# A change to a kernel

A Trainium2 kernel in raw Bass. Each change is traced through the code before it is run; then its result is given, and at the end why.

## The inputs

From the reference program:

~~~python
kernel_name = 'mk_gnn_preln_d2_gnn_r64_707eb5'
~~~

The reference program's inputs, by name, type and shape:

~~~text
x: float32 [100000, 32]
src: int32 [50000]
dst: int32 [50000]
edge_attr_2: float32 [50000, 2]
L0_gnn_weight: float32 [9, 32, 32]
L0_gnn_root_w: float32 [32, 32]
L0_gnn_root_b: float32 [32]
L1_gnn_W_gat: float32 [32, 256]
L1_gnn_att_src: float32 [8, 32]
L1_gnn_att_dst: float32 [8, 32]
L1_gnn_bias_gat: float32 [32]
L1_gnn_w1: float32 [32, 128]
L1_gnn_b1: float32 [128]
L1_gnn_w2: float32 [128, 32]
L1_gnn_b2: float32 [32]
L1_gnn_g1: float32 [32]
L1_gnn_be1: float32 [32]
L1_gnn_g2: float32 [32]
L1_gnn_be2: float32 [32]
~~~

## The kernel

This version passes the check below. Parts that the changes do not touch are left out, as marked.

~~~python
import concourse.bass as bass
from concourse import mybir
from concourse.alu_op_type import AluOpType as ALU
from contextlib import ExitStack
F32 = mybir.dt.float32
I32 = mybir.dt.int32
ACT = mybir.ActivationFunctionType
AX = mybir.AxisListType
N, E, F, H, HID, KS = 100000, 50000, 32, 8, 128, 9
P = 125
TN = N // P
NB, NJ, CE = 5, 5, 16
SE = NJ * CE
TE = NB * SE
NC = NB * NJ
CN = TN // NC
W = CE * F
G = CE // 4
GF = 4 * F
WT = G * P
EPS = 1e-5
SLOPE = 0.2
DMAS = 16 * CE
N_BOOT = 6 * 4 + 2 + 2 + 2 + 4
HALVES = 2 * NJ
UNIT_AT = (0, 1, 3, 4, 6, 7, 9)
UNIT_AT_D = (0, 1, 2)
NU, ND = len(UNIT_AT), len(UNIT_AT_D)
SLOTS = NU + ND
assert NB * SLOTS * CE == TN and SLOTS == 2 * NJ
CREDIT = 4
class Uses:
    def __init__(self, depth=1):
        self.depth, self.base, self.n = depth, 0, 0
    def next(self):
        self.at = self.base + self.n
        self.room = self.at + CREDIT - min(self.n, self.depth - 1)
        bank = self.n % self.depth
        self.n += 1
        return self.at, bank
    def loop(self, b, per):
        self.first = self.base + self.n
        self.base, self.n = self.first + b * per, 0
    def end(self, times, per):
        assert self.n == per, (self.n, per)
        self.base, self.n = self.first + times * per, 0
    def restart(self):
        self.base, self.n = self.base + self.n, 0
DIFF_T = (0, 3, 0, 3, 0)
NORMED = (2, 0)
HE = (0, 3, 4, 0, 3)
B_USES = dict(t=3 * NU + 5 * NJ, c=3 * NU + 4 * NJ, f=4 * NU, n=3 * NU + 2 * NJ)
D_USES = dict(t=2 * NJ + 3 * ND, c=2 * NJ + 3 * ND, f=4 * ND, n=NJ + 3 * ND)
def node_stages(starts, waves, w):
    at = {}
    for stage, lag in (("n3", 2), ("n2", 1), ("n1", 0)):
        for u, start in enumerate(starts):
            if (start + lag) % waves == w:
                at[stage] = (u, start + lag >= waves)
    return at
def turn(h, first=False, last=False):
    at = node_stages(UNIT_AT, HALVES, h)
    for stage, lag in ((("e3", 1), ("e1", 0)) if h % 2 == 0 else (("e4", 1), ("e2", 0))):
        at[stage] = ((h // 2 - lag) % NJ, h // 2 < lag)
    return {stage: (n, back) for stage, (n, back) in at.items() if not (first and back or last and not back)}
def gnn_program(nc, x, src, dst, edge_attr, w0, root_w, root_b, w_gat, att_src, att_dst, bias_gat,
                w1, b1, w2, b2, g1, be1, g2, be2, out):
    x1_table = nc.dram_tensor("x1_table", [N, F], F32, kind="Internal").ap()
    x1_plain = nc.dram_tensor("x1_plain", [P, TN * F], F32, kind="Internal").ap()
    x1_dst = nc.dram_tensor("x1_dst", [NC, P, W], F32, kind="Internal").ap()
    base_dst = nc.dram_tensor("base_dst", [NC, P, W], F32, kind="Internal").ap()
    x_rows = x.rearrange("(p t) f -> p (t f)", p=P)
    x1_rows = x1_table[0:N, :].rearrange("(p t) f -> p (t f)", p=P)
    out_rows = out.rearrange("(p t) f -> p (t f)", p=P)
    edge_slots = lambda a: a.rearrange("(b p s) -> p b s", b=NB, p=P)
    with ExitStack() as ctx:
        sb = lambda name, shape, dt=F32: ctx.enter_context(nc.sbuf_tensor(name, shape, dt))
        ps = lambda name: ctx.enter_context(nc.psum_tensor(name, [128, 512], F32))
        sem = lambda name: ctx.enter_context(nc.semaphore(name))
        region1 = sb("region1", [128, TE * F])
        region2 = sb("region2", [128, TE * F])
        msgs = diff = region1
        beta = region2[:, 0:H * TE]
        self_logit = region2[:, H * TE:2 * H * TE]
        denom = region2[:, 2 * H * TE:3 * H * TE]
        masked = region2[:, 3 * H * TE:4 * H * TE]
        weighted = region2[:, 3 * H * TE:3 * H * TE + 2048]
        flat2 = lambda at, n: region2[:, 2 * H * TE + at * W:2 * H * TE + (at + n) * W].rearrange("p (k w) -> p k w", w=W)
        rows_out, base_out, spare = flat2(0, NJ), flat2(NJ, 2), flat2(NJ + 2, 3)
        basis = region2[:, 0:TE * KS]
        products = region2[:, TE * KS:TE * KS + 2 * KS * GF]
        w0_bd = region2[:, 5904:5904 + KS * GF]
        attr = region1[:, 0:800]
        hats = region1[:, 800:3200]
# ... lines 95 to 97 left out
        row_i = region1[0:1, 6500:6500 + 2 * NB * P].bitcast(I32)
        dst_i = region1[:, 7800:7800 + TE].bitcast(I32)
        dst_f = region1[:, 8200:8200 + TE]
        att = region1[:, 8600:8600 + 2 * H * F].rearrange("p (k c) -> p k c", k=2)
        gat = region1[:, 9200:9200 + H * F]
        ring = sb("ring", [128, NJ, W])
        index = sb("index", [128, NJ, CE], I32)
        index_out = sb("index_out", [128, NJ, CE], I32)
        nodes = sb("nodes", [128, NJ, 2 * W])
        xT = sb("xT", [128, 3, WT]); hT = sb("hT", [128, 5, WT])
        sq = sb("sq", [128, 4, W]); hrow = sb("hrow", [128, 4, W])
        var = sb("var", [128, 5, CE]); std = sb("std", [128, 5, CE]); rstd = sb("rstd", [128, 5, CE])
        hid = sb("hid", [128, 4, WT])
        stage = sb("stage", [128, W])
        ident = sb("ident", [128, 128]); ident_bias = sb("ident_bias", [128, 128]); center = sb("center", [128, GF])
        root_bd = sb("root_bd", [128, GF])
        gat_bd = sb("gat_bd", [128, H * GF])
        base_bd = sb("base_bd", [128, GF])
        att_vec = sb("att_vec", [128, 2 * H])
        att_bd = sb("att_bd", [128, 4, 2 * H]); src_bd = sb("src_bd", [128, 4, H])
# ... lines 118 to 121 left out
        g2_b = sb("g2_b", [128, F]); be2_b = sb("be2_b", [128, F])
        cont = sb("cont", [128, TE]); cont_next = sb("cont_next", [128, TE])
        head = sb("head", [128, TE]); tail = sb("tail", [128, TE])
        degree = sb("degree", [128, TE])
        scatter_to = sb("scatter_to", [128, TE], I32)
        row_cont = sb("row_cont", [33, NB * P]); row_pass = sb("row_pass", [33, NB * P])
        row_pass_back = sb("row_pass_back", [33, NB * P])
        tails = sb("tails", [128, 2 * NB * (F + 1)]); tails_row = sb("tails_row", [33, 1 + P])
        carry_in = sb("carry_in", [33, P]); carry_row = sb("carry_row", [128, P]); carry_last = sb("carry_last", [33, 1])
        carry = sb("carry", [128, 2 * NB * (F + 1)])
        next_i = sb("next_i", [128, NB], I32)
        a_ends, a_in = region2[0:F + 1, 0:1 + 2 * NB * P], region2[0:F + 1, 1280:1280 + NB * P]
        a_carry = region2[0:F + 1, 1920:1920 + NB * P], region2[0:F + 1, 2560:2560 + NB * P]
        flat = nodes[0:H, :, :].rearrange("p j w -> p (j w)")
        s_ends, s_in, s_carry = flat[:, 0:1 + 2 * NB * P], (flat[:, 1280:1280 + NB * P], flat[:, 1920:1920 + NB * P]), \
            (flat[:, 2560:2560 + NB * P], flat[:, 3200:3200 + NB * P])
        T = [ps(f"T{i}") for i in range(2)]
        C = [ps(f"C{i}") for i in range(2)]
        V = [ps(f"V{i}") for i in range(4)]
        VE = [V[0], V[1], C[1], T[1]]
        edges_in = sem("edges_in"); ends_in = sem("ends_in")
        boot_dma = sem("boot_dma"); boot_pool = sem("boot_pool"); boot_dve = sem("boot_dve")
        boot_pe = sem("boot_pe"); boot_act = sem("boot_act")
        ring_dma = [sem(f"ring_dma{j}") for j in range(NJ)]
        index_in = [sem(f"index_in{j}") for j in range(NJ)]
        ring_used = sem("ring_used")
        ring_filled = sem("ring_filled")
        nodes_in = [sem(f"nodes_in{j}") for j in range(NJ)]
        nodes_ready = sem("nodes_ready")
        base_ready = sem("base_ready")
        rows_used = sem("rows_used")
        nodes_out = [sem(f"nodes_out{j}") for j in range(NJ)]
        unit_in = [sem(f"unit_in{k}") for k in range(SLOTS)]
        unit_out = [sem(f"unit_out{k}") for k in range(SLOTS)]
        unit_done = sem("unit_done")
        x1_ready = sem("x1_ready")
# ... lines 158 to 177 left out
        normed = lambda k: unit(hrow, k) if k < 4 else unit(spare, 1)
        summed = unit(spare, 2)
        place = lambda k: nodes[0:P, k // 2, k % 2 * W:(k % 2 + 1) * W]
        BOOT = 0
        @block.sync
        def _(sp):
            n = [0]
            def load(to, frm, done=None, **kw):
                sp.dma_start(to, frm, **kw).then_inc(done or boot_dma, 16)
                n[0] += done is None
            def index_load(of, b, j, done):
                if done is not None:
                    sp.wait_ge(ring_dma[j], done)
                rows = of.rearrange("(b p j s) -> b p j s", b=NB, p=P, j=NJ)
                sp.dma_start(index[0:P, j, :], rows[b, :, j, :] if isinstance(b, int) else rows[bass.ds(b, 1), :, j, :]).then_inc(index_in[j], 16)
            for j in range(NJ):
                index_load(src, 0, j, None)
            load(dst_i[0:P, :].rearrange("p (b s) -> p b s", b=NB), edge_slots(dst), edges_in)
            load(attr[0:P, :].rearrange("p (b s) -> p b s", b=NB), edge_attr.rearrange("(b p s) a -> p b (s a)", b=NB, p=P), edges_in)
            for j in range(NJ):
                sp.dma_start(nodes[0:P, j, :], x_rows[:, j * 2 * W:(j + 1) * 2 * W]).then_inc(nodes_in[j], 16)
            sp.wait_ge(boot_dve, 1)
            ends = dst.rearrange("(c s) -> s c", s=SE)
            load(row_i[0:1, 0:NB * P], ends[0:1, :], ends_in, allow_slow_non_contiguous=True)
            load(row_i[0:1, NB * P:2 * NB * P], ends[SE - 1:SE, :], ends_in, allow_slow_non_contiguous=True)
            first = ends[0, :].rearrange("(b p) -> p b", b=NB)
            load(next_i[0:P - 1, :], first[1:P, :], ends_in, allow_slow_non_contiguous=True)
            load(next_i[P - 1:P, 0:NB - 1], first[0:1, 1:NB], ends_in, allow_slow_non_contiguous=True)
            sp.wait_ge(boot_pool, 3)
            for t in range(4):
                q = slice(t * F, (t + 1) * F)
                load(w0_bd[q, :].rearrange("f (k t o) -> f k t o", k=KS, t=4)[:, :, t, :], w0.rearrange("k f o -> f k o"))
                load(root_bd[q, q], root_w)
                load(gat[q, :], w_gat)
                load(w1_q[q, t, :], w1)
                load(cols[q, 1:2], g1.rearrange("(f a) -> f a", a=1))
                load(cols[q, 2:3], be1.rearrange("(f a) -> f a", a=1))
            load(cols[:, 0:1], b1.rearrange("(f a) -> f a", a=1))
            load(w2_c[:, :], w2)
            for k, v in enumerate((att_src, att_dst)):
                load(att[:, k, :], v.rearrange("(a h) f -> a (h f)", a=1).to_broadcast([128, H * F]))
            for k, v in enumerate((g2, be2)):
                load((g2_b, be2_b)[k][0:P, :], v.rearrange("(a f) -> a f", a=1).to_broadcast([P, F]))
            for k, v in enumerate((bias_gat, b2)):
                load(bias_row[0:1, k, 0:F], v.rearrange("(a f) -> a f", a=1))
            load(nodes[P:P + 1, :, :].rearrange("a j (s f) -> a (j s) f", f=F),
                 root_b.rearrange("(a b f) -> a b f", a=1, b=1).to_broadcast([1, NJ * 2 * CE, F]))
            load(ring[P:P + 1, :, :].rearrange("a j (s f) -> a (j s) f", f=F),
                 root_b.rearrange("(a b f) -> a b f", a=1, b=1).to_broadcast([1, NJ * CE, F]))
            assert n[0] == N_BOOT, n[0]
            def a_chunk(b, j, more):
                c = b * NJ + j
                index_load(src if more else dst, b + 1 if more else 0, j, (b + 1) * DMAS)
                sp.wait_ge(nodes_ready, c + 1)
                for to in (x1_rows, x1_plain):
                    sp.dma_start(to[:, bass.ds(c * 2 * W, 2 * W)], nodes[0:P, j, :]).then_inc(nodes_out[j], 16)
                if more:
                    sp.wait_ge(nodes_out[j], (b + 1) * 32)
                    sp.dma_start(nodes[0:P, j, :], x_rows[:, bass.ds((c + NJ) * 2 * W, 2 * W)]).then_inc(nodes_in[j], 16)
            sp.wait_ge(boot_dve, 2)
            with sp.Fori(0, NB - 1) as b:
                for j in range(NJ):
                    a_chunk(b, j, True)
            for j in range(NJ):
                a_chunk(NB - 1, j, False)
            def unit_load(u, k):
                sp.dma_start(place(k), x1_plain[:, bass.ds(u * W, W)]).then_inc(unit_in[k], 16)
            def unit_store(u, k, count):
                sp.wait_ge(unit_done, count)
                sp.dma_start(out_rows[:, bass.ds(u * W, W)], place(k)).then_inc(unit_out[k], 16)
# ... lines 248 to 253 left out
            def b_turn(b, h, at, more):
# ... lines 255 to 264 left out
                if "e2" in at:
                    j = at["e2"][0]
                    sp.wait_ge(x1_ready, b * NJ + j + 1)
                    sp.dma_start(x1_dst[bass.ds(b * NJ + j, 1), :, :].rearrange("a p w -> (a p) w"), unit(rows_out, j)).then_inc(x1_saved[j], 16)
                if "e4" in at:
                    j, back = at["e4"]
# ... lines 271 to 278 left out
            for h in range(HALVES):
                b_turn(NB - 1, h, turn(h), False)
            for h in range(2):
                b_turn(NB, h, turn(h, last=True), False)
            def d_turn(b, w, more):
                if more:
                    index_load(src, b + 1, w, (2 * NB + b + 1) * DMAS)
                at = node_stages(UNIT_AT_D, NJ, w)
                if "n3" in at:
                    u, k = at["n3"][0], NU + at["n3"][0]
                    unit_store(NB * NU + b * ND + u, k, NB * NU + b * ND + u + 1)
                    if more:
                        sp.wait_ge(unit_out[k], (b + 1) * 16)
                        unit_load(NB * NU + (b + 1) * ND + u, k)
# ... lines 293 to 295 left out
            for w in range(NJ):
                d_turn(NB - 1, w, False)
            def e_load(c, j):
                sp.dma_start(nodes[0:P, j, 0:W], x1_dst[bass.ds(c, 1), :, :].rearrange("a p w -> (a p) w")).then_inc(nodes_in[j], 16)
                sp.dma_start(nodes[0:P, j, W:2 * W], base_dst[bass.ds(c, 1), :, :].rearrange("a p w -> (a p) w")).then_inc(nodes_in[j], 16)
# ... lines 301 to 313 left out
            for j in range(NJ):
                sp.wait_ge(ring_dma[j], 4 * NB * DMAS)
        @block.gpsimd
        def _(pool):
            pool.memset(ident[:, :], 0.0).then_inc(boot_pe, 1)
            pool.memset(w0_bd[:, :], 0.0).then_inc(boot_pool, 1)
            pool.memset(root_bd[:, :], 0.0).then_inc(boot_pool, 1)
            pool.memset(w1_q[:, :, :], 0.0).then_inc(boot_pool, 1)
            pool.wait_ge(boot_pe, 1)
            pool.affine_select(out=ident[:, :], in_=ident[:, :], compare_op=ALU.not_equal, fill=1.0, base=0,
                               pattern=[[-1, 128]], channel_multiplier=1).then_inc(boot_pool, 1)
            pool.wait_ge(boot_pool, 4)
            pool.affine_select(out=ident_bias[:, :], in_=ident[:, :], compare_op=ALU.is_gt, fill=1.0, base=P,
                               pattern=[[0, 128]], channel_multiplier=-1).then_inc(boot_pool, 1)
            pool.iota(scatter_to[:, :], pattern=[[P * SE, NB], [1, SE]], base=N, channel_multiplier=SE).then_inc(boot_pool, 1)
            last_row = pool.to_reg(N - 1)
            def gather(table, j):
                pool.sem_inc(cleared, 1)
                for s in range(CE):
                    pool.indirect_dma_start(
                        out=ring[0:P, j, s * F:(s + 1) * F], out_offset=None, in_=table,
                        in_offset=bass.IndirectOffsetOnAxis(ap=index[0:P, j, s:s + 1], axis=0)).then_inc(ring_dma[j], 16)
            def gather_phase(table, phase, used):
                with pool.Fori(0, NB) as b:
                    for j in range(NJ):
                        pool.wait_ge(index_in[j], 16 * NB * phase + 16 * (b + 1))
                        pool.wait_ge(ring_used, NC * used + b * NJ + j + 1)
                        gather(table, j)
            gather_phase(x[:, :], 0, 0)
            def gather_dst(b, j):
                pool.wait_ge(index_in[j], 16 * NB + 16 * (b + 1))
                pool.wait_ge(ring_used, NC + b * NJ + j + 1)
                gather(x[:, :], j)
            def scatter_x1(c, j):
                pool.wait_ge(x1_ready, c + 1)
                pool.sem_inc(cleared, 1)
                for s in range(CE):
                    pool.indirect_dma_start(
                        out=x1_table[:, :], out_offset=bass.IndirectOffsetOnAxis(ap=index_out[0:P, j, s:s + 1], axis=0),
                        in_=rows_out[0:P, j, s * F:(s + 1) * F], in_offset=None,
                        bounds_check=last_row, oob_is_err=False).then_inc(rows_landed[j], 16)
            for j in range(NJ):
                gather_dst(0, j)
            for j in range(NJ):
                pool.wait_ge(nodes_out[j], NB * 32)
            with pool.Fori(0, NB - 1) as b:
                for j in range(NJ):
                    scatter_x1(b * NJ + j, j)
                    gather_dst(b + 1, j)
            for j in range(NJ):
                scatter_x1((NB - 1) * NJ + j, j)
            for j in range(NJ):
                pool.wait_ge(rows_landed[j], NB * DMAS)
            gather_phase(x1_table[0:N, :], 2, 2)
            for k in range(SLOTS):
                pool.wait_ge(unit_out[k], 16 * NB)
            with pool.Fori(0, NB) as b:
                for j in range(NJ):
                    pool.wait_ge(ring_filled, b * NJ + j + 1)
                    pool.sem_inc(cleared, 1)
                    for s in range(CE):
                        pool.indirect_dma_start(
                            out=out[:, :], out_offset=bass.IndirectOffsetOnAxis(ap=index_out[0:P, j, s:s + 1], axis=0),
                            in_=ring[0:P, j, s * F:(s + 1) * F], in_offset=None,
                            bounds_check=last_row, oob_is_err=False).then_inc(ring_dma[j], 16)
        @block.tensor
        def _(pe):
            tq, cq, vq, fq = Uses(2), Uses(2), Uses(4), Uses(4)
            mm = nc.tensor.matmul
            pe.sem_inc(ring_used, NJ)
            def transpose(rows, then=None):
                at, bank = tq.next()
                pe.wait_ge(t_done, tq.room)
                for g in range(G):
                    i = nc.tensor.transpose(T[bank][:, g * P:(g + 1) * P], rows[:, g * GF:(g + 1) * GF], ident[0:P, 0:P])
                    i.then_inc(t_ready, 1) if g == G - 1 else None
                return at
            def product(cols_T, right, n=GF, bias=None, plus=None, t_at=None, frees=None):
                at, bank = cq.next()
                pe.wait_ge(c_done, cq.room)
# ... lines 394 to 408 left out
            for m in range(2):
                for q, (lo, hi) in enumerate(((0, 4 * P), (4 * P, NB * P))):
                    to = V[1][0:33, m * 128:m * 128 + P] if q else V[2 * m][0:33, 0:4 * P]
                    mm(to, ones[0:1, 0:33], row_s[0:1, m * NB * P + lo:m * NB * P + hi],
                       start=True, stop=True).then_inc(boot_pe, 1)
            pe.wait_ge(boot_dma, 16 * N_BOOT)
            nc.tensor.transpose(V[3][:, 256:256 + GF], root_bd[:, :], ident[:, :]).then_inc(boot_pe, 1)
            pe.wait_ge(t_done, CREDIT)
            def hidden(nT, quarters=range(4)):
                for t in quarters:
                    at, bank = fq.next()
                    pe.wait_ge(f_done, fq.room)
                    mm(V[4 - fq.depth + bank][:, 0:WT], w1_q[:, t, :], nT, start=True, stop=True).then_inc(f_ready, 1)
            def back_product(nT):
                at, bank = cq.next()
                pe.wait_ge(c_done, cq.room)
                mm(C[bank][0:P, :], ones[:, 0:P], bias_row[:, 1, :], start=True, stop=True, skip_group_check=True)
                for g in range(G):
                    mm(C[bank][0:P, g * GF:(g + 1) * GF], nT[:, g * P:(g + 1) * P], center[:, :], start=False, stop=True, skip_group_check=True)
                for t in range(4):
                    pe.wait_ge(f_done, fq.at - 3 + t + 1 + CREDIT)
                    for g in range(G):
                        i = mm(C[bank][0:P, (4 * g + t) * F:(4 * g + t + 1) * F], hid[:, t, g * P:(g + 1) * P], w2_c[:, :],
                               start=False, stop=True, skip_group_check=True)
                i.then_inc(c_ready, 1)
            def to_T(cols_T, right, t_at, bias=None, plus=None):
                at, bank = tq.next()
                pe.wait_ge(t_done, tq.room)
                pe.wait_ge(t_done, t_at + 1 + CREDIT)
                if plus is not None:
                    mm(T[bank][0:P, :], ident_bias[0:P + 1, 0:P], plus, start=True, stop=True, skip_group_check=True)
                else:
                    mm(T[bank][0:P, :], ones[:, 0:P], bias_row[:, bias, :], start=True, stop=True, skip_group_check=True)
                for g in range(G):
                    i = mm(T[bank][0:P, g * GF:(g + 1) * GF], cols_T[:, g * P:(g + 1) * P], right, start=False, stop=True, skip_group_check=True)
                i.then_inc(t_ready, 1)
            def values(j, g, pieces):
                for q in pieces:
                    at, bank = vq.next()
                    pe.wait_ge(v_done, vq.room)
                    mm(V[bank][0:P, 0:3 * GF], hT[:, HE[j], g * P:(g + 1) * P], w0_bd[:, q * 3 * GF:(q + 1) * 3 * GF],
                       start=True, stop=True).then_inc(v_ready, 1)
            st_t, st = {}, {}
            def a_wave(jx, jh, jv, b):
                h, old = {}, st_t.get("h0")
                def rows_T(k):
                    if jh is not None:
                        pe.wait_ge(c_done, st[k] + 1 + CREDIT)
                        h[k] = transpose(unit(hrow, k))
                def center_rows(k):
                    if jx is not None:
                        if k == 0:
                            pe.wait_ge(ring_dma[jx], (b + 1) * DMAS)
                        if k == 1:
                            pe.wait_ge(nodes_in[jx], (b + 1) * 16)
                        t = transpose(unit(ring, jx) if k == 0 else nodes[0:P, jx, (k - 1) * W:k * W])
                        return t
                def centred(k, t):
                    if jx is not None:
                        st[k] = product(xT[:, k, :], center[:, :], t_at=t, frees=ring_used if k == 0 else None)
                def dense(k):
                    if jh is not None:
                        to_T(hT[:, k, :], root_bd[:, :], h[k], plus=nodes[0:P + 1, jh, (k - 1) * W:k * W])
                def weigh(g, *pieces):
                    if jv is not None:
                        if g == 0 and pieces[0] == 0:
                            pe.wait_ge(t_done, old + 1 + CREDIT)
                        values(jv, g, pieces)
# ... lines 477 to 492 left out
                if jh is not None:
                    st_t["h0"] = h[0]
            def a_block(b, first, last=False):
                for w in range(2 if last else NJ):
                    if first and w == 1:
                        pe.wait_ge(boot_dve, 4)
                    a_wave(None if last else w, None if first and w == 0 or last and w == 1 else (w - 1) % NJ,
                           None if first and w < 2 else (w - 2) % NJ, b)
# ... lines 501 to 526 left out
            def b_turn(b, at):
# ... lines 528 to 546 left out
                if "e1" in at:
                    j = at["e1"][0]
                    pe.wait_ge(ring_dma[j], (NB + b + 1) * DMAS)
                    t["e1"] = transpose(unit(ring, j))
                if "e2" in at:
# ... lines 552 to 584 left out
            for h in range(2):
                b_turn(NB, turn(h, last=True))
            def d_turn(b, w, first=False, last=False):
                at = {} if last else node_stages(UNIT_AT_D, NJ, w)
                t = {}
# ... lines 590 to 603 left out
                if not last:
                    pe.wait_ge(ring_dma[w], (2 * NB + b + 1) * DMAS)
                    t["d1"] = transpose(unit(ring, w))
                if not first:
# ... lines 608 to 650 left out
            def x_rows(j, c):
                pe.wait_ge(stage_ready, c + 1)
                st["x"] = transpose(stage[0:P, :])
            def x_values(j, g):
                if g == 0:
                    pe.wait_ge(t_done, st["x"] + 1 + CREDIT)
                for q in range(2):
                    at, bank = vq.next()
                    pe.wait_ge(v_done, vq.room)
                    mm(VE[bank][0:P, :], hT[:, DIFF_T[j], g * P:(g + 1) * P], gat_bd[:, q * 512:(q + 1) * 512],
                       start=True, stop=True).then_inc(v_ready, 1)
# ... lines 662 to 705 left out
        def _(act):
# ... lines 707 to 710 left out
            def evac(to, rows=128, width=WT, func=ACT.Copy, **kw):
                at, bank = tq.next()
                act.wait_ge(t_ready, at + 1)
                nc.scalar.activation(to, T[bank][0:rows, 0:width], func, **kw).then_inc(t_done, 1)
            def square(k, rows=None):
                if rows is None:
                    at, bank = cq.next()
                    act.wait_ge(c_ready, at + 1)
                    rows = C[bank][0:P, :]
                nc.scalar.activation(squares(k), rows, ACT.Square).then_inc(sq_ready, 1)
            def root(k):
                at, _ = nq.next()
                act.wait_ge(var_ready, at + 1)
                nc.scalar.activation(unit(std, k), unit(var, k), ACT.Sqrt, scale=1.0 / F, bias=cols[0:P, 3:4]).then_inc(std_ready, 1)
            def hidden(quarters=range(4)):
                for t in quarters:
                    at, bank = fq.next()
                    act.wait_ge(f_ready, at + 1)
                    nc.scalar.activation(hid[:, t, :], V[4 - fq.depth + bank][:, 0:WT], ACT.Relu, bias=cols[:, 0:1]).then_inc(f_done, 1)
            def affine():
                evac(xT[:, 2, :], func=ACT.Identity, scale=cols[:, 1:2], bias=cols[:, 2:3])
            def a_wave(jx, jh):
                x, h = jx is not None, jh is not None
                if h: evac(hT[:, HE[jh], :]); evac(hT[:, 1, :]); root(2)
                if x: evac(xT[:, 0, :]); square(0)
                if h: evac(nodes[0:P, jh, 0:W], rows=P, width=W); evac(hT[:, 2, :])
                if x: root(0); evac(xT[:, 1, :]); square(1)
                if h:
                    evac(nodes[0:P, jh, W:2 * W], rows=P, width=W)
                    act.wait_ge(t_done, tq.at + 1 + CREDIT)
                    act.sem_inc(nodes_ready, 1)
                if x: root(1); evac(xT[:, 2, :]); square(2)
            def a_block(first, last=False):
                for w in range(2 if last else NJ):
                    a_wave(None if last else w, None if first and w == 0 or last and w == 1 else (w - 1) % NJ)
# ... lines 746 to 794 left out
            for h in range(2):
                b_turn(NB, turn(h, last=True))
            def d_turn(w, first=False, last=False):
                at = {} if last else node_stages(UNIT_AT_D, NJ, w)
                if "n3" in at: affine()
# ... lines 800 to 823 left out
            for m in range(2):
                if m == 1:
                    for k in range(2):
                        half = beta[0:P, k * H * TE // 2:(k + 1) * H * TE // 2]
                        act.wait_ge(exp_in, k + 1)
                        nc.scalar.activation(half, half, ACT.Exp).then_inc(exp_ready, 1)
# ... lines 830 to 835 left out
            def x_stage(c):
                nc.scalar.activation(stage[0:P, :], diff[0:P, bass.ds(c * W, W)], ACT.Copy).then_inc(stage_ready, 1)
# ... lines 838 to 864 left out
                e_block(b + 1, b)
                tq.end(NB - 1, 2 * NJ + 2); cq.end(NB - 1, NJ); fq.end(NB - 1, 4 * NJ); nq.end(NB - 1, 2 * NJ)
            e_block(None, NB - 1)
        @block.vector
        def _(dve):
            v = nc.vector
            steps = Uses()
            R = NB * P
            tq, cq, vq, nq, rq = Uses(2), Uses(2), Uses(4), Uses(), Uses(2)
            slots = lambda a: a.rearrange("p (s f) -> p s f", f=F)
            wide = lambda a: a.unsqueeze(2).to_broadcast([P, CE, F])
            def step(i):
                at, _ = steps.next()
                i.then_inc(dve_step, 1)
                dve.wait_ge(dve_step, at + 1)
            dve.sem_inc(c_done, CREDIT)
            dve.sem_inc(v_done, CREDIT)
            dve.sem_inc(msgs_done, CREDIT)
            v.memset(cols[:, 3:4], EPS)
            v.memset(bias_row[:, :, :], 0.0)
            v.memset(next_i[:, :], -1).then_inc(boot_dve, 1)
            for a, value in ((ones, 1.0), (gat_bd, 0.0), (center, 0.0), (att_bd, 0.0), (src_bd, 0.0),
                             (cont, 0.0), (cont_next, 0.0), (row_cont, 0.0), (row_pass, 0.0),
                             (row_pass_back, 0.0), (tails_row, 0.0), (carry_last, 0.0), (tails, 0.0), (carry_row, 0.0)):
                i = v.memset(a[:, :] if len(a.shape) == 2 else a[:, :, :], value)
            step(i)
            for t in range(4):
                q = slice(t * F, (t + 1) * F)
                i = v.memset(center[q, q], 1.0 / F)
            step(i)
            dve.wait_ge(boot_pool, 6)
# ... lines 896 to 900 left out
            hat = hats[0:P, :].rearrange("p (k t a) -> p a k t", a=2, k=3)
            of = lambda k: hats[0:P, k * 2 * TE:(k + 1) * 2 * TE]
            step(v.tensor_scalar(u, u, 1.0, 0.0, ALU.min, ALU.max))
            v.tensor_scalar(of(0), u, -2.0, 1.0, ALU.mult, ALU.add)
# ... lines 905 to 909 left out
            step(v.tensor_scalar(of(1), of(1), -2.0, 1.0, ALU.mult, ALU.add))
            for k in range(KS):
                i = v.tensor_tensor(basis[0:P, :].rearrange("p (g k t) -> p g k t", k=KS, t=4)[:, :, k, :],
                                    hat[:, 0, k // 3, :].rearrange("p (g t) -> p g t", t=4),
                                    hat[:, 1, k % 3, :].rearrange("p (g t) -> p g t", t=4), ALU.mult)
# ... lines 915 to 920 left out
            v.tensor_tensor(blocks(cont_next)[:, :, 0:SE - 1], *same, ALU.is_equal)
            v.tensor_tensor(blocks(head), d, d[:, :, 0:1].to_broadcast([P, NB, SE]), ALU.is_equal)
            v.tensor_tensor(blocks(tail), d, d[:, :, SE - 1:SE].to_broadcast([P, NB, SE]), ALU.is_equal)
            nxt, on, past = hrow[0:P, 0, 0:NB], hrow[0:P, 1, 0:TE], hrow[0:P, 2, 0:TE]
            v.tensor_copy(nxt, next_i[0:P, :])
            step(v.tensor_copy(past, scatter_to[0:P, :]))
# ... lines 927 to 940 left out
            v.tensor_tensor(row_pass_back[:, 0:R - 1], row_cont[:, 1:R], whole[:, 1:R], ALU.mult)
            dve.wait_ge(boot_dma, 16 * N_BOOT)
            dve.wait_ge(boot_pe, 6)
            step(v.tensor_copy(root_bd[:, :], V[3][:, 256:256 + GF]))
            dve.sem_inc(boot_dve, 2)
            def spread(k):
                at, _ = nq.next()
                dve.wait_ge(sq_ready, at + 1)
                v.tensor_reduce(unit(var, k), slots(squares(k)), AX.X, ALU.add).then_inc(var_ready, 1)
                return at
            def scale_of(k, at):
                dve.wait_ge(std_ready, at + 1)
                step(v.reciprocal(unit(rstd, k), unit(std, k)))
            def bank_ready():
                at, bank = cq.next()
                dve.wait_ge(c_ready, at + 1)
                return at, C[bank][0:P, :]
            def relu_rows(k, at):
                _, rows = bank_ready()
                scale_of(k, at)
                v.scalar_tensor_tensor(out=slots(normed(k)), in0=slots(rows), scalar=0.0, in1=wide(unit(rstd, k)),
                                       op0=ALU.max, op1=ALU.mult).then_inc(c_done, 1)
            def rows_over_std(k, at):
                at_c, rows = bank_ready()
                scale_of(k, at)
                v.tensor_tensor(slots(unit(hrow, k)), slots(rows), wide(unit(rstd, k)), ALU.mult).then_inc(c_done, 1)
                return at_c
            def scan_block(rows, b):
                here = bass.ds(b * SE, SE)
                feature = rows[0:P, :].rearrange("p (t f) -> p t f", f=F)
                dve.wait_ge(msgs_done, rq.at + 1 + CREDIT)
                for f in range(F):
                    i = v.tensor_tensor_scan(feature[:, here, f], cont[0:P, here], feature[:, here, f], 0.0, ALU.mult, ALU.add)
                step(i)
                return feature
            def total_block(b):
                here = slice(b * SE, (b + 1) * SE)
                feature = msgs[0:P, :].rearrange("p (t f) -> p t f", f=F)[:, here, :]
                on = cont_next[0:P, here]
                step(v.scalar_tensor_tensor(out=feature, in0=on.unsqueeze(2).to_broadcast([P, SE, F]), scalar=-1.0, in1=feature,
                                            op0=ALU.add, op1=ALU.mult))
                for f in range(F):
                    i = v.tensor_tensor_scan(feature[:, ::-1, f], on[:, ::-1], feature[:, ::-1, f], 0.0, ALU.mult, ALU.add)
                step(i)
# ... lines 985 to 1017 left out
            def a_wave(x, cv):
                pending = []
                def products_of(g):
                    rq.next()
                    dve.wait_ge(msgs_done, rq.room)
                    for q in range(3):
                        at, bank = vq.next()
                        dve.wait_ge(v_ready, at + 1)
                        to = (g % 2) * KS * GF + q * 3 * GF
                        v.tensor_tensor(products[0:P, to:to + 3 * GF].rearrange("p (k o) -> p k o", o=F),
                                        V[bank][0:P, 0:3 * GF].rearrange("p (k o) -> p k o", o=F),
                                        basis[0:P, bass.ds((cv * G + g) * 4 * KS + q * 12, 12)].unsqueeze(2).to_broadcast([P, 12, F]),
                                        ALU.mult).then_inc(v_done, 1)
                    pending.append((g, at))
                def sum_of():
                    g, at = pending.pop(0)
                    dve.wait_ge(v_done, at + 1 + CREDIT)
                    v.tensor_reduce(msgs[0:P, bass.ds(cv * W + g * GF, GF)],
                                    products[0:P, (g % 2) * KS * GF:(g % 2 + 1) * KS * GF].rearrange("p (k c) -> p c k", k=KS),
                                    AX.X, ALU.add).then_inc(msgs_done, 1)
# ... lines 1038 to 1048 left out
                if back: sum_of()
            def a_block(b, first, last=False):
                for w in range(2 if last else NJ):
                    a_wave(not last, None if first and w < 2 else b * NJ + w - 2)
                    if first and w == 0:
                        make_weights()
                    if w == 1 and not first:
                        scan_block(msgs, b - 1)
                    if (w == 3 or last and w == 1) and not first:
                        total_block(b - 1)
# ... lines 1059 to 1094 left out
            def finish_rows(x1_part, to, at, signal):
                at_c = rows_over_std(3, at)
                v.tensor_tensor(slots(x1_part), slots(x1_part), be2_b[0:P, :].unsqueeze(1).to_broadcast([P, CE, F]), ALU.add)
                dve.wait_ge(c_done, at_c + 1 + CREDIT)
                step(v.tensor_tensor(slots(unit(hrow, 3)), slots(unit(hrow, 3)), g2_b[0:P, :].unsqueeze(1).to_broadcast([P, CE, F]), ALU.mult))
                v.tensor_tensor(to, x1_part, unit(hrow, 3), ALU.add).then_inc(signal, 1)
            heads_of = lambda a: a[0:P, :].rearrange("p (h t) -> p h t", h=H)
            def logits_dst(c):
                now = bass.ds(c * CE, CE)
                _, rows = bank_ready()
                logits = rows[:, 0:2 * H * CE].rearrange("p (s h) -> p h s", h=2 * H)
                step(v.tensor_copy(heads_of(beta)[:, :, now], logits[:, H:2 * H, :]))
                own = heads_of(self_logit)[:, :, now]
                v.tensor_tensor(own, logits[:, 0:H, :], heads_of(beta)[:, :, now], ALU.add).then_inc(c_done, 1)
                dve.wait_ge(c_done, cq.at + 1 + CREDIT)
                step(v.scalar_tensor_tensor(out=own, in0=own, scalar=SLOPE, in1=own, op0=ALU.mult, op1=ALU.max))
            def logits_src(c):
                now = bass.ds(c * CE, CE)
                v.tensor_tensor(diff[0:P, bass.ds(c * W, W)], unit(hrow, 0), diff[0:P, bass.ds(c * W, W)], ALU.subtract)
                _, rows = bank_ready()
                bt = heads_of(beta)[:, :, now]
                v.tensor_tensor(bt, rows[:, 0:H * CE].rearrange("p (s h) -> p h s", h=H), bt, ALU.add).then_inc(c_done, 1)
                dve.wait_ge(c_done, cq.at + 1 + CREDIT)
                step(v.scalar_tensor_tensor(out=bt, in0=bt, scalar=SLOPE, in1=bt, op0=ALU.mult, op1=ALU.max))
                step(v.tensor_tensor(bt, bt, heads_of(self_logit)[:, :, now], ALU.subtract))
            st = {}
            def aggregate(b, c):
                here, rows = bass.ds(c * CE, CE), msgs[0:P, bass.ds(c * W, W)]
                for d, ends in enumerate((head, tail)):
                    step(v.tensor_tensor(slots(summed), carry[0:P, bass.ds((d * NB + b) * (F + 1), F)].unsqueeze(1).to_broadcast([P, CE, F]),
                                         wide(ends[0:P, here]), ALU.mult))
                    step(v.tensor_tensor(rows, rows, summed, ALU.add))
                step(v.tensor_tensor(slots(rows), slots(rows), wide(degree[0:P, here]), ALU.mult))
            def b_turn(b, at):
# ... lines 1129 to 1147 left out
                if "e2" in at:
# ... lines 1149 to 1152 left out
                    _, rows = bank_ready()
                    v.tensor_tensor(unit(rows_out, j), rows, msgs[0:P, bass.ds(c * W, W)], ALU.add).then_inc(c_done, 1)
                    v.tensor_copy(index_out[0:P, j, :], scatter_to[0:P, bass.ds(c * CE, CE)]).then_inc(x1_ready, 1)
                if "n1" in at: relu_rows(1, spread(1))
            cq.restart()
# ... lines 1158 to 1161 left out
            STEPS = 4 * NU + NJ * (1 + 5 + 1 + 2)
# ... lines 1163 to 1167 left out
            for h in range(2):
                b_turn(NB, turn(h, last=True))
            def d_turn(b, w, first=False, last=False):
                at = {} if last else node_stages(UNIT_AT_D, NJ, w)
                norm = {}
# ... lines 1173 to 1197 left out
            with dve.Fori(0, NB - 1) as b:
                D_STEPS = 3 * NJ + 1 + 4 * ND
# ... lines 1200 to 1208 left out
            def to_segments(a):
                for h in range(H):
                    own = heads_of(a)[:, h, ::-1]
                    i = v.tensor_tensor_scan(own, cont_next[0:P, ::-1], own, 0.0, ALU.mult, ALU.max)
                step(i)
# ... lines 1214 to 1261 left out
            def x_products(c, g, pending):
                rq.next()
                dve.wait_ge(msgs_done, rq.room)
                for q in range(2):
                    at, bank = vq.next()
                    dve.wait_ge(v_ready, at + 1)
                    to = (g % 2) * H * GF + q * 512
                    v.tensor_tensor(weighted[0:P, to:to + 512].rearrange("p (h t o) -> p h t o", h=4, t=4),
                                    VE[bank][0:P, :].rearrange("p (h t o) -> p h t o", h=4, t=4),
                                    heads_of(beta)[:, 4 * q:4 * q + 4, bass.ds(c * CE + 4 * g, 4)].unsqueeze(3).to_broadcast([P, 4, 4, F]),
                                    ALU.mult).then_inc(v_done, 1)
                pending.append((g, at))
            def x_sum(c, pending):
                g, at = pending.pop(0)
                dve.wait_ge(v_done, at + 1 + CREDIT)
                v.tensor_reduce(diff[0:P, bass.ds(c * W + g * GF, GF)],
                                weighted[0:P, (g % 2) * H * GF:(g % 2 + 1) * H * GF].rearrange("p (h c) -> p c h", h=H),
                                AX.X, ALU.add).then_inc(msgs_done, 1)
            def e_block(x_block, y_block):
                x, y = x_block is not None, y_block is not None
                pending, spreads = [], {}
                def y_sum(j):
                    c = y_block * NJ + j
                    if j > 0:
                        dve.wait_ge(row_ready, y_block * NJ + j)
                    step(v.tensor_tensor(slots(unit(hrow, 1)), carry[0:P, 0:F].unsqueeze(1).to_broadcast([P, CE, F]),
                                         wide(head[0:P, bass.ds(c * CE, CE)]), ALU.mult))
                    step(v.tensor_tensor(unit(hrow, 1), unit(hrow, 1), diff[0:P, bass.ds(c * W, W)], ALU.add))
                    dve.wait_ge(nodes_in[j], NB * 16 + (y_block + 1) * 32)
                    v.tensor_tensor(unit(hrow, 1), unit(hrow, 1), nodes[0:P, j, W:2 * W], ALU.add).then_inc(sum_ready, 1)
                def y_norm(j):
                    scale_of(2, spreads["sum"])
                    v.tensor_tensor(slots(unit(hrow, NORMED[j % 2])), slots(unit(hrow, 1)), wide(unit(rstd, 2)), ALU.mult).then_inc(row_ready, 1)
                def y_finish(j):
                    dve.wait_ge(ring_dma[j], (3 * NB + y_block) * DMAS)
                    c = y_block * NJ + j
                    v.tensor_copy(index_out[0:P, j, :], scatter_to[0:P, bass.ds(c * CE, CE)])
                    finish_rows(nodes[0:P, j, 0:W], ring[0:P, j, :], spreads["ff"], ring_filled)
                    dve.wait_ge(ring_filled, c + 1)
                    dve.sem_inc(rows_used, 1)
# ... lines 1302 to 1337 left out
            with dve.Fori(0, NB - 1) as b:
                STEPS = 3 + 5 * NJ
# ... lines 1340 to 1344 left out
_INS = ["x", "src", "dst", "edge_attr_2", "L0_gnn_weight", "L0_gnn_root_w", "L0_gnn_root_b", "L1_gnn_W_gat",
        "L1_gnn_att_src", "L1_gnn_att_dst", "L1_gnn_bias_gat", "L1_gnn_w1", "L1_gnn_b1", "L1_gnn_w2", "L1_gnn_b2",
        "L1_gnn_g1", "L1_gnn_be1", "L1_gnn_g2", "L1_gnn_be2"]
def kernel(**inputs):
# ... lines 1349 to 1353 left out
    for name in _INS:
        a = np.ascontiguousarray(inputs[name])
        arrays[f"in_{name}"] = a
        args.append(nc.dram_tensor(f"in_{name}", a.shape, mybir.dt.from_np(a.dtype), kind="ExternalInput").ap())
    out = nc.dram_tensor("out_rows", (N, F), F32, kind="ExternalOutput").ap()
# ... lines 1359 to 1362 left out
~~~

## The check

Each version is built for the chip and then run in the instruction-level simulator with its race detector on. The run must end, and the outputs must be finite and agree with the reference within bounds. A version can fail by a data race, a semaphore race, a deadlock, NaN or inf, wrong values, a read of memory that it has not written, or a refusal by the build. The simulator fills memory that was never written with NaN and refuses most reads of bytes that still belong to an earlier tile.

## Change 1, to the kernel above

~~~diff
--- before.py
+++ after.py
@@ -21,7 +21,7 @@
 EPS = 1e-5
 SLOPE = 0.2
 DMAS = 16 * CE
-N_BOOT = 6 * 4 + 2 + 2 + 2 + 4
+N_BOOT = 6 * 4 + 2 + 2 + 2 + 3
 HALVES = 2 * NJ
 UNIT_AT = (0, 1, 3, 4, 6, 7, 9)
 UNIT_AT_D = (0, 1, 2)
@@ -29,6 +29,7 @@
 SLOTS = NU + ND
 assert NB * SLOTS * CE == TN and SLOTS == 2 * NJ
 CREDIT = 4
+ROWS = 128
 class Uses:
     def __init__(self, depth=1):
         self.depth, self.base, self.n = depth, 0, 0
@@ -139,6 +140,7 @@
         C = [ps(f"C{i}") for i in range(2)]
         V = [ps(f"V{i}") for i in range(4)]
         VE = [V[0], V[1], C[1], T[1]]
+        index_set = sem("index_set"); root_b_in = sem("root_b_in")
         edges_in = sem("edges_in"); ends_in = sem("ends_in")
         boot_dma = sem("boot_dma"); boot_pool = sem("boot_pool"); boot_dve = sem("boot_dve")
         boot_pe = sem("boot_pe"); boot_act = sem("boot_act")
@@ -190,6 +192,9 @@
                     sp.wait_ge(ring_dma[j], done)
                 rows = of.rearrange("(b p j s) -> b p j s", b=NB, p=P, j=NJ)
                 sp.dma_start(index[0:P, j, :], rows[b, :, j, :] if isinstance(b, int) else rows[bass.ds(b, 1), :, j, :]).then_inc(index_in[j], 16)
+            sp.dma_start(ring[P:128, :, :].rearrange("a j (s f) -> a (j s) f", f=F),
+                         root_b.rearrange("(a b f) -> a b f", a=1, b=1).to_broadcast([128 - P, NJ * CE, F])).then_inc(root_b_in, 16)
+            sp.wait_ge(index_set, 2)
             for j in range(NJ):
                 index_load(src, 0, j, None)
             load(dst_i[0:P, :].rearrange("p (b s) -> p b s", b=NB), edge_slots(dst), edges_in)
@@ -222,8 +227,6 @@
                 load(bias_row[0:1, k, 0:F], v.rearrange("(a f) -> a f", a=1))
             load(nodes[P:P + 1, :, :].rearrange("a j (s f) -> a (j s) f", f=F),
                  root_b.rearrange("(a b f) -> a b f", a=1, b=1).to_broadcast([1, NJ * 2 * CE, F]))
-            load(ring[P:P + 1, :, :].rearrange("a j (s f) -> a (j s) f", f=F),
-                 root_b.rearrange("(a b f) -> a b f", a=1, b=1).to_broadcast([1, NJ * CE, F]))
             assert n[0] == N_BOOT, n[0]
             def a_chunk(b, j, more):
                 c = b * NJ + j
@@ -331,14 +334,16 @@
                 pool.sem_inc(cleared, 1)
                 for s in range(CE):
                     pool.indirect_dma_start(
-                        out=ring[0:P, j, s * F:(s + 1) * F], out_offset=None, in_=table,
-                        in_offset=bass.IndirectOffsetOnAxis(ap=index[0:P, j, s:s + 1], axis=0)).then_inc(ring_dma[j], 16)
+                        out=ring[0:ROWS, j, s * F:(s + 1) * F], out_offset=None, in_=table,
+                        in_offset=bass.IndirectOffsetOnAxis(ap=index[0:ROWS, j, s:s + 1], axis=0),
+                        bounds_check=last_row, oob_is_err=False).then_inc(ring_dma[j], 16)
             def gather_phase(table, phase, used):
                 with pool.Fori(0, NB) as b:
                     for j in range(NJ):
                         pool.wait_ge(index_in[j], 16 * NB * phase + 16 * (b + 1))
                         pool.wait_ge(ring_used, NC * used + b * NJ + j + 1)
                         gather(table, j)
+            pool.wait_ge(root_b_in, 16)
             gather_phase(x[:, :], 0, 0)
             def gather_dst(b, j):
                 pool.wait_ge(index_in[j], 16 * NB + 16 * (b + 1))
@@ -349,13 +354,14 @@
                 pool.sem_inc(cleared, 1)
                 for s in range(CE):
                     pool.indirect_dma_start(
-                        out=x1_table[:, :], out_offset=bass.IndirectOffsetOnAxis(ap=index_out[0:P, j, s:s + 1], axis=0),
-                        in_=rows_out[0:P, j, s * F:(s + 1) * F], in_offset=None,
+                        out=x1_table[:, :], out_offset=bass.IndirectOffsetOnAxis(ap=index_out[0:ROWS, j, s:s + 1], axis=0),
+                        in_=rows_out[0:ROWS, j, s * F:(s + 1) * F], in_offset=None,
                         bounds_check=last_row, oob_is_err=False).then_inc(rows_landed[j], 16)
             for j in range(NJ):
                 gather_dst(0, j)
             for j in range(NJ):
                 pool.wait_ge(nodes_out[j], NB * 32)
+            pool.wait_ge(index_set, 2)
             with pool.Fori(0, NB - 1) as b:
                 for j in range(NJ):
                     scatter_x1(b * NJ + j, j)
@@ -373,8 +379,8 @@
                     pool.sem_inc(cleared, 1)
                     for s in range(CE):
                         pool.indirect_dma_start(
-                            out=out[:, :], out_offset=bass.IndirectOffsetOnAxis(ap=index_out[0:P, j, s:s + 1], axis=0),
-                            in_=ring[0:P, j, s * F:(s + 1) * F], in_offset=None,
+                            out=out[:, :], out_offset=bass.IndirectOffsetOnAxis(ap=index_out[0:ROWS, j, s:s + 1], axis=0),
+                            in_=ring[0:ROWS, j, s * F:(s + 1) * F], in_offset=None,
                             bounds_check=last_row, oob_is_err=False).then_inc(ring_dma[j], 16)
         @block.tensor
         def _(pe):
@@ -877,6 +883,9 @@
                 at, _ = steps.next()
                 i.then_inc(dve_step, 1)
                 dve.wait_ge(dve_step, at + 1)
+            v.memset(index[96:128, :, :], N).then_inc(index_set, 1)
+            v.memset(index_out[96:128, :, :], N).then_inc(index_set, 1)
+            v.memset(region2[96:128, 5904 + KS * GF:2 * H * TE + NJ * W], 0.0)
             dve.sem_inc(c_done, CREDIT)
             dve.sem_inc(v_done, CREDIT)
             dve.sem_inc(msgs_done, CREDIT)
~~~

### Trace

1. The diff, hunk by hunk.
- `N_BOOT` 34 to 33.
- `ROWS = 128`.
- New semaphores `index_set`, `root_b_in`.
- SP: `root_b` goes first into `ring[125:128]` on `root_b_in`, then `sp.wait_ge(index_set, 2)`.
- SP: the old `ring[P:P + 1]` load on `boot_dma` is removed.
- Pool `gather`: `ring` and `index` over 128 partitions, with a bounds check.
- Pool: `wait_ge(root_b_in, 16)` before the first gather.
- Pool `scatter_x1`: `index_out` and `rows_out` over 128 partitions. `wait_ge(index_set, 2)` precedes the loop.
- Pool final scatter: `index_out` and `ring` over 128 partitions.
- DVE: three memsets on partitions 96:128, of `index`, `index_out` and a range of `region2`. The third has no increment.

2. Does `N_BOOT` match? Loads on `boot_dma`: 24 in the `t` loop, then `cols` and `w2_c` (2), `att` (2), `g2`/`be2` (2), `bias_row` (2), `nodes` row 125 (1). The total is 33 = 24+2+2+2+3, so the assert holds. PE and DVE wait for 528, the full count. The new load uses a raw `dma_start` and is not counted.

3. Can the new waits hang? The two `index_set` increments are DVE's first instructions and wait on nothing. SP's `root_b` DMA is its first instruction. Both semaphores reach their only totals, 2 and 16, and the waits ask for exactly those. No cycle and no partial count.

4. `index`. The memset writes rows 96..127 with N = 100000. `index_load` writes rows 0..124 after `index_set` reaches 2, so the overlap 96..124 is ordered memset first. Pool reads after `index_in[j]`, which follows that DMA and therefore the memset. Rows 125..127 keep 100000, above `last_row` = 99999, and are skipped on every trip, b = 0 to b = 4 of every phase. The gather from `x1_table[0:N, :]` has the same bound.

5. `ring` rows 125..127. Writer: the `root_b` DMA, shape [3, 80, 32], with a broadcast source. The gathers now name those rows as destination and Pool waits `root_b_in` first. PE's read of row 125 as `plus` sits in `product`, partly left out. It formerly rested on `boot_dma`; it now rests on `ring_dma`, which follows a gather that follows `root_b_in`. The printed PE waits (`pe.wait_ge(ring_dma[j], (NB + b + 1) * DMAS)`) come before the ring's use. That skipped rows keep their contents is the premise of the existing `oob_is_err=False` scatters; for a gather the Trainium skill does not say. The final scatter reads rows 125..127, all written by that DMA, and its indices there are N.

6. `index_out`. The memset comes before Pool's first scatter through `pool.wait_ge(index_set, 2)`. DVE's later `tensor_copy(index_out[0:P, j, :], ...)` follows many `step` waits. The repeated index N in rows 125..127 is out of bounds, so no destination row is written twice.

7. The `region2` memset: range in elements. Start 5904 + 9·128 = 7056. End 2·8·400 + 5·512 = 6400 + 2560 = 8960. `rows_out` is 6400..8960. `w0_bd` is 5904..7056 on all 128 partitions, zeroed by Pool and loaded by SP. So 6400..7056 of rows 125..127 is written through `w0_bd` and 7056..8960 by the new memset, and the widened scatter source has no unwritten byte. The memset does not overlap `w0_bd`. `products` ends at 3600 + 2304 = 5904 and `basis` at 3600, both clear of it. `base_out` starts at 8960, also clear.

8. Is the memset ordered before its readers? It has no increment. Completion is carried by later DVE increments: `boot_dve`, and `step(i)` after the boot memsets, which DVE itself waits on. The Trainium skill, "PSUM — Partial Sum Buffer", gives the VectorE queue as strict FIFO. Pool's first `scatter_x1` waits `x1_ready`, a DVE increment in phase B, far later. The read of rows 125..127 is behind the memset. The PE reads of `w0_bd` are reads like the scatter's, and the `w0_bd` loads landed before `boot_dma` = 528, which DVE waits for ahead of any `x1_ready`.

9. Does the memset meet another engine at boot? Its bytes are partitions 96..127, columns 7056..8960. The printed boot temporaries (`attr`, `hats`, `row_i`, `dst_i`, `dst_f`, `att`, `gat`) are in `region1`. `a_ends`, `a_in`, `a_carry` use partitions 0..32. Pool's `memset(w0_bd)` stops at column 7055. Lines 95 to 97 define further views and are left out. No printed writer collides.

10. Do later writers meet the widened accesses? `denom` is 6400..9600 and covers `rows_out`. Its writes are left out. The scatters' reads are closed by `pool.wait_ge(rows_landed[j], NB * DMAS)` = 1280, then phase 2 gathers, which PE waits on through `ring_dma`, and DVE through PE's `c_ready`. Every scatter read of rows 125..127 completes with the same increment that covered rows 0..124, so anything ordered after one is ordered after the other. For `ring`, gathers wait `ring_used`, the PE increment passed as `frees`; where it is attached in `product` is left out. In phase A, `frees=ring_used` goes with `product(xT[:, 0, :], ...)`, after the transpose of `ring`. In phase B a `plus` read of `ring[0:P + 1]` would read rows 0..124 in the same matmul as row 125, so the release that already protects those rows protects row 125.

11. Semaphore counts. Each indirect DMA still adds 16. The Trainium skill, "DMA: Bandwidth & Descriptors", states that on SWDGE all 16 engines post their increment whatever the shape. `ring_dma[j]` runs 256, 512, ... up to 4·5·256 = 5120 as before, and each slot has one semaphore. `index_in`, `rows_landed`, `cleared` are unchanged.

12. Legality and neighbours. The memsets start at partition 96, a quadrant start, over 32 partitions. An int32 memset already appears for `next_i`; 100000 is below 2^24 and exact. The three memsets are adjacent on DVE and touch different tensors, and the next ones write `cols` and `bias_row`. `last_row` is defined before `gather`, and the pairing `bounds_check`, `oob_is_err=False` goes on Pool, the engine for indirect DMAs. SBUF and PSUM use does not grow. The list of semaphores gains two against the 256 on the core, of which some are reserved. The removed load took no wait with it beyond its 16 counts, settled in step 2.

13. Weighing. No printed line gives a certain fault. The riskiest new access is the gather naming `ring[125:128]` as destination while row 125 must keep `root_b`. It is closed for ordering by `pool.wait_ge(root_b_in, 16)` and for content by indices of N set before `sp.wait_ge(index_set, 2)`. Next in risk are the unsignalled `region2` memset against the views in lines 95 to 97, and a skipped gather row being overwritten, which would give wrong values. The forecast is that the version passes.

Verdict before the run: it passes the check (chance of passing: 77 in 100).

### Result

The version passed the check. It also gave the right result on a Trainium2 chip.

## Why change 1 passed

A near version read memory that it had not written, or went out of bounds:

~~~text
RuntimeError: Attempt to read data for sbuf tensor region2 (id: 7) accessed memory that's partially uninitialized
~~~

From that version to this one:

~~~diff
--- before.py
+++ after.py
@@ -193,6 +193,6 @@
                 rows = of.rearrange("(b p j s) -> b p j s", b=NB, p=P, j=NJ)
                 sp.dma_start(index[0:P, j, :], rows[b, :, j, :] if isinstance(b, int) else rows[bass.ds(b, 1), :, j, :]).then_inc(index_in[j], 16)
-            sp.dma_start(ring[P:P + 1, :, :].rearrange("a j (s f) -> a (j s) f", f=F),
-                         root_b.rearrange("(a b f) -> a b f", a=1, b=1).to_broadcast([1, NJ * CE, F])).then_inc(root_b_in, 16)
+            sp.dma_start(ring[P:128, :, :].rearrange("a j (s f) -> a (j s) f", f=F),
+                         root_b.rearrange("(a b f) -> a b f", a=1, b=1).to_broadcast([128 - P, NJ * CE, F])).then_inc(root_b_in, 16)
             sp.wait_ge(index_set, 2)
             for j in range(NJ):
@@ -886,4 +886,5 @@
             v.memset(index[96:128, :, :], N).then_inc(index_set, 1)
             v.memset(index_out[96:128, :, :], N).then_inc(index_set, 1)
+            v.memset(region2[96:128, 5904 + KS * GF:2 * H * TE + NJ * W], 0.0)
             dve.sem_inc(c_done, CREDIT)
             dve.sem_inc(v_done, CREDIT)
~~~

The easiest place to break was the widened scatter source. `scatter_x1` now reads `rows_out[0:ROWS, j, s * F:(s + 1) * F]`, while DVE fills `unit(rows_out, j)` only on rows 0..124. Before the change, `0:P` kept the read inside those rows.

`rows_out` is columns 6400..8960 of `region2`. On rows 125..127, `pool.memset(w0_bd[:, :], 0.0)` covers up to 7056. The new `v.memset(region2[96:128, 5904 + KS * GF:2 * H * TE + NJ * W], 0.0)` covers 7056..8960. Pool reads these bytes only after `pool.wait_ge(x1_ready, c + 1)`, a later DVE increment.

The near version lacked that memset and stopped on a read of `region2` that was "partially uninitialized". The message names no instruction. The only read of `region2` that the change widens is the source of `scatter_x1`, and its first slice to cross 7056 is j = 1, s = 4, columns 7040..7072.

The deciding rule comes from the message and the diff together: in the simulator, every row named in an indirect scatter's source must have been written, even where its index N is out of bounds and the row is skipped.

The other difference, `ring[P:128, :, :]` instead of `ring[P:P + 1, :, :]`, gives rows 126 and 127 a writer before the final scatter reads `ring[0:ROWS, ...]`. A failure there was not run, because `region2` stopped the near version first.

The trace in hindsight. Step 7 decided it: the recount gives 7056 and 8960, and the near version failed without exactly that memset. Step 13 ranked the `ring` gather above it, though the demonstrated fault was the `region2` coverage.

Steps 5 and 10 rested on left-out lines of `product` (the `plus` read of row 125 and where `ring_used` is incremented). Step 9 rested on left-out views, and step 10 also on the unseen `denom` writes.

The pass settles that no race was found with those views. The right result on the chip indicates that a skipped gather row keeps `root_b` in `ring` row 125, which step 5 left open.

To carry over. When an indirect scatter is widened from 125 to 128 partitions with out-of-bounds indices on the extra rows, check that every column of its source on those rows has a writer ordered before the scatter. Compute the column ranges where the source aliases another view of the same tensor.
